# A change to a kernel

A Trainium2 kernel in raw Bass for eight cores. Each change is traced through the code before it is run; then its result is given, and at the end why.

## The inputs

From the reference program:

~~~python
kernel_name = 'mk_adaln_ffn_d2_seqx_r4_e9cbd0'
~~~

The reference program's inputs, by name, type and shape, before any split over the cores:

~~~text
x: float32 [64, 64, 1024]
cond_128: float32 [64, 128]
fside_S_0: float32 [64]
L0_cond_W0: float32 [128, 128]
L0_cond_b0: float32 [128]
L0_cond_W1: float32 [128, 128]
L0_cond_b1: float32 [128]
L0_cond_W2: float32 [128, 8]
L0_cond_b2: float32 [8]
L0_cond_weight: float32 [8, 64, 64, 1]
L0_cond_bias_k: float32 [8, 64]
L0_ffn_A: float32 [64, 16, 1024]
L0_ffn_B: float32 [64, 1024, 16]
L0_ffn_Wr: float32 [64, 1024]
L1_cond_weight: float32 [64, 16, 9]
L1_cond_c_weight: float32 [64, 128]
L1_ffn_qw: int32 [1024, 1024]
L1_ffn_sw: float32 []
L1_ffn_bias: float32 [1024]
~~~

## The kernel

This version passes the check below. Parts that the changes do not touch are left out, as marked.

~~~python
import numpy as np
import concourse.bass as bass
from concourse import mybir
from contextlib import ExitStack
NCORES = 8
def adaln_ffn_core(nc, x, xa, mlp, rowvec, mixk, wr, a1, an, b, q, conv_taps, sw, bias, out):
    f32, f32r, bf16, i32 = mybir.dt.float32, mybir.dt.float32r, mybir.dt.bfloat16, mybir.dt.int32
    ALU, ACT, AX = mybir.AluOpType, mybir.ActivationFunctionType, mybir.AxisListType
    P = 128
    T, _, L = x.shape
    NG, CG = 4, 16
    C = NG * CG
    BT = P // C
    NB = BT * T
    NK = rowvec.shape[1] // T - C // T
    ROWS = T * P
    E = HID = P
    LC = L // P
    KX = wr.shape[1] // LC
    JC = an.shape[0]
    R = JC * P // KX
    D = NO = L
    HALF = 512
    KH = JC // 2
    SCALING = 32.0 / R
    LOWEST = -3.4028234663852886e38
    PH = P // CG
    M = L // PH
    PAD = 4
    NQ = 2
    OG = C // NG
    assert M == P and PH * OG == P and BT == 2 and NB * C == ROWS == HALF and D == 2 * HALF and JC * P == 2 * HALF
    EMB, W0, B0, W1, B1, W2 = 0, NB, NB + HID, NB + HID + 1, NB + 2 * HID + 1, NB + 2 * HID + 2
    B2, FSIDE = 0, T * NK
    WK = 0
    CW = WK + C * NK
    OWN = CW + C
    DIAG = OWN + BT
    BIAS_K = DIAG + NK
    MIXK = BIAS_K + P
    with ExitStack() as ctx:
        base = -(-nc.sbuf_base // 64) * 64
        SIZE = {f32: 4, f32r: 4, i32: 4, bf16: 2}
        free = [base]
        def sb(name, shape, dt=f32, at=free):
            size = SIZE[dt]
            for n in shape[1:]:
                size *= n
            here = at[0]
            at[0] += -(-size // 32) * 32
            return nc.alloc_sbuf_tensor_at(name, shape, dt, offset=here)
        xb_at = [free[0]]
        xb = sb("xb", [P, T, L])
        xb_end = free[0]
        NRAW = 4
# ... lines 56 to 81 left out
        NLATE = 3
# ... lines 83 to 122 left out
        agg_w = sb("agg_w", [P, T, P], f32, xb_at)
        prod = sb("prod", [P, 2, C, NK], f32, xb_at)
        assert xb_at[0] <= xb_end
        bias_hi = sb("bias_hi", [P, T, P], f32r, stage_at)
        ones_r = sb("ones_r", [P, P], f32r, stage_at)
        assert stage_at[0] <= stage_end
        mlp_sb = sb("mlp_sb", [P, NB + 2 * HID + 2 + NK], f32, early_at)
        mixk_sb = sb("mixk_sb", [P, MIXK], f32, early_at)
        rowvec_sb = sb("rowvec_sb", [1, T * NK + C], f32, early_at)
        h_mlp = sb("h_mlp", [HID, 2, NB], f32, early_at)
        h_own = sb("h_own", [HID, T, P], f32, early_at)
        ones = sb("ones", [P, P], f32, early_at)
        l_max = sb("l_max", [P, T], f32, early_at)
        l_sum = sb("l_sum", [P, T], f32, early_at)
        l_inv = sb("l_inv", [P, T], f32, early_at)
        l_exp = sb("l_exp", [P, T, NK], f32, early_at)
        att = sb("att", [P, T, NK], f32, early_at)
        att_diag = sb("att_diag", [P, T, NK], f32, early_at)
        att_own = sb("att_own", [P, T], f32, early_at)
        agg_sum = sb("agg_sum", [P, 2, C], f32, early_at)
        rsw = sb("rsw", [P, KX], f32, early_at)
        warm = sb("warm", [P, 1], f32, early_at)
        assert early_at[0] <= b_hi_end
        s_pre = sb("s_pre", [P, T, KX], f32, early2_at)
        s_all = sb("s_all", [P, T, KX], f32, early2_at)
        best = sb("best", [P, T, 2, 8], f32, early2_at)
        e_sum = sb("e_sum", [P, T], f32, early2_at)
        e_inv = sb("e_inv", [P, T], f32, early2_at)
        gates = sb("gates", [P, T, P // KX, KX], f32, early2_at)
        stack2 = sb("stack2", [P, KX], f32, early2_at)
        ctx_own = sb("ctx_own", [NB, C], f32, early2_at)
        filler = sb("filler", [P, HALF], bf16, early2_at)
        assert early2_at[0] <= b_lo_end
        s_cut = prod[:, 0, :, :].rearrange("p c k -> p (c k)")[:, 0:T * KX].rearrange("p (t k) -> p t k", k=KX)
        s_rest = prod[:, 1, :, :].rearrange("p c k -> p (c k)")[:, 0:T * KX].rearrange("p (t k) -> p t k", k=KX)
        s_exp = prod[:, 0, :, :].rearrange("p c k -> p (c k)")[:, T * KX:2 * T * KX].rearrange("p (t k) -> p t k", k=KX)
        ctx_rows = nc.dram_tensor("ctx_rows", [NB, C], f32, kind="Internal").ap()
        x1_phases = nc.dram_tensor("x1_phases", [T, PH, P, M], f32, kind="Internal").ap()
        ps = ctx.enter_context(nc.psum_tensor("ps", [P, 8, HALF], f32))
        P0 = (0, 1, 2, 3)
        SC_T, SMALL, AGG_B = 4, 5, 7
        MLP, LOGITS, CTX = 0, 2 * NB, 2 * NB + T * NK
        P1 = (6, 7, 0, 1)
        S_PRE, SC, G_T = 0, T * KX, 6
        MIX = ((2, 3, 4, 5), (6, 7, 0, 1), (6, 7, 0, 1), (6, 7, 0, 1))
        X1 = (2, 3)
        Z = (4, 6)
        Y = (0, 1)
        def sem(name):
            return ctx.enter_context(nc.semaphore(name))
        mlp_in, rowvec_in, mixk_in = sem("mlp_in"), sem("rowvec_in"), sem("mixk_in")
        x_in = [sem(f"x_in{t}") for t in range(T)]
        wr_in, taps_in, bias_in = sem("wr_in"), sem("taps_in"), sem("bias_in")
        raw_in = [sem(f"raw_in{i}") for i in range(len(slots))]
        zeroed, consts, stack_sb, filler_sb = sem("zeroed"), sem("consts"), sem("stack_sb"), sem("filler_sb")
        hid_ps, hid_sb, h_own_sb, logits_ps = sem("hid_ps"), sem("hid_sb"), sem("h_own_sb"), sem("logits_ps")
        soft, soft_exp, att_sb, att_own_sb = sem("soft"), sem("soft_exp"), sem("att_sb"), sem("att_own_sb")
        x_hi_sb, x_lo_sb, x_bf_sb = sem("x_hi_sb"), sem("x_lo_sb"), sem("x_bf_sb")
        a0_hi_sb, a1_hi_sb, a0_lo_sb, a1_lo_sb = sem("a0_hi_sb"), sem("a1_hi_sb"), sem("a0_lo_sb"), sem("a1_lo_sb")
        step_ps, p_ps, p_hi_sb, p_lo_sb = sem("step_ps"), sem("p_ps"), sem("p_hi_sb"), sem("p_lo_sb")
        mix_step, agg_w_sb, agg_hi_sb, agg_lo_sb = sem("mix_step"), sem("agg_w_sb"), sem("agg_hi_sb"), sem("agg_lo_sb")
        agg_bf_sb = sem("agg_bf_sb")
        ones_r_sb, bias_hi_sb, bias_lo_sb = sem("ones_r_sb"), sem("bias_hi_sb"), sem("bias_lo_sb")
        bias_terms_sb, agg_b_ps, agg_b_sb = sem("bias_terms_sb"), sem("agg_b_ps"), sem("agg_b_sb")
        ctx_ps, ctx_sb, ctx_out, ctx_in = sem("ctx_ps"), sem("ctx_sb"), sem("ctx_out"), sem("ctx_in")
        wr_hi_sb, wr_lo_sb, rsw_sb, rs_sb = sem("wr_hi_sb"), sem("wr_lo_sb"), sem("rsw_sb"), sem("rs_sb")
        sc_t_ps, sc_t_sb, s_pre_ps, s_pre_sb, sc_ps = (sem("sc_t_ps"), sem("sc_t_sb"), sem("s_pre_ps"), sem("s_pre_sb"),
                                                       sem("sc_ps"))
# ... lines 191 to 203 left out
        LOADS = [(("xa", 0), 4), (("xa", 1), 5), (("xa", 2), 6), (("xa", 3), 7), (("xa", 4), 8), (("xa", 5), 9),
                 (("xa", 6), 10), (("xa", 7), 0), (("a1", 0), 1), (("a1", 1), 2), (("a1", 2), 3), (("a1", 3), 4),
                 (("an", 0), 5), (("an", 1), 6), (("an", 2), 7), (("an", 3), 8),
                 (("an", 4), 0), (("an", 5), 1), (("an", 6), 2), (("an", 7), 3)]
# ... lines 208 to 210 left out
        ORDER = [load for load, _ in LOADS]
        SLOT = dict(LOADS)
        SOURCE = {"xa": xa, "a1": a1, "an": an, "b": b, "q": q}
        def users(which, n):
            place = ORDER.index((which, n))
            return [load for load in ORDER[:place] if SLOT[load] == SLOT[which, n]]
        def raw_of(which, n):
            return slots[SLOT[which, n]]
        def raw_arrived(which, n):
            return raw_in[SLOT[which, n]], 16 * (len(users(which, n)) + 1)
        def a_lo_of(c):
            return a_lo[:, c, :]
        def a1_raw(c):
            return raw_of("a1", c // 2)[:, c % 2 * HALF:(c % 2 + 1) * HALF]
        def pair(t, half):
            at = MIX[t][2 * half]
            return ps[:, at:at + 2, :].rearrange("p k n -> p (k n)").rearrange("p (c u n) -> p c u n", u=2, n=P)
        block = ctx.enter_context(nc.Block())
        @block.sync
        def _(sp):
            def raw_free(which, n):
                if which == "xa":
                    sp.wait_ge(x_lo_sb, n + 1)
                    sp.wait_ge(a0_lo_sb, n + 1)
                elif which == "a1":
                    sp.wait_ge(a1_lo_sb, 2 * n + 2)
                elif which == "an":
                    sp.wait_ge(rs_sb, n + 1)
                elif which == "b":
                    sp.wait_ge(b_lo_sb, n + 1)
                else:
                    sp.wait_ge(q_sb, n + 1)
            def load(which, n):
                if users(which, n):
                    raw_free(*users(which, n)[-1])
                slot = SLOT[which, n]
                dst = slots[slot][:, :]
                sp.dma_start(dst.bitcast(i32) if which == "q" else dst, SOURCE[which][n, :, :]).then_inc(raw_in[slot], 16)
            sp.dma_start(mlp_sb[:, :], mlp).then_inc(mlp_in, 16)
            load("xa", 0)
            sp.dma_start(rowvec_sb[:, :], rowvec).then_inc(rowvec_in, 16)
            load("xa", 1)
            load("xa", 2)
            sp.dma_start(mixk_sb[:, :], mixk).then_inc(mixk_in, 16)
            load("xa", 3)
            load("xa", 4)
            sp.dma_start(wr_raw[:, :, :].rearrange("p c k -> p (c k)"), wr).then_inc(wr_in, 16)
            for c in range(5, LC):
                load("xa", c)
            for n in range(LC // 2):
                load("a1", n)
            for n in range(4):
                load("an", n)
            for n in range(3):
                load("b", n)
            sp.wait_ge(ctx_sb, 1)
            sp.dma_start(ctx_rows, ctx_own[:, :]).then_inc(ctx_out, 16)
            for n in range(4, JC):
                load("an", n)
            sp.wait_ge(ctx_out, 16)
            for n in range(3, 7):
                load("b", n)
            sp.wait_ge(sc_t_ps, 1)
            sp.dma_start(xb[:, 0, :], x[0, :, :]).then_inc(x_in[0], 16)
            sp.wait_ge(rsw_sb, 1)
            sp.wait_ge(agg_b_ps, 1)
            sp.dma_start(xb[:, 1, :], x[1, :, :]).then_inc(x_in[1], 16)
            sp.wait_ge(sc_ps, 1)
            sp.wait_ge(agg_lo_sb, T)
            sp.dma_start(xb[:, 2, :], x[2, :, :]).then_inc(x_in[2], 16)
            load("b", 7)
            sp.wait_ge(gates_sb, 1 + P // KX)
            sp.dma_start(xb[:, 3, :], x[3, :, :]).then_inc(x_in[3], 16)
            sp.dma_start(taps_raw[:, :, :, :].rearrange("p q g n -> p (q g n)"), conv_taps).then_inc(taps_in, 16)
            sp.dma_start(sw_bc[:, :], sw.broadcast_to([P, 1])).then_inc(bias_in, 16)
            sp.dma_start(bias_bc[:, :], bias.broadcast_to([P, NO])).then_inc(bias_in, 16)
            sp.dma_start(ctx_bc[:, :], ctx_rows.rearrange("(one b) o -> one (b o)", one=1)
                         .broadcast_to([P, NB * C])).then_inc(ctx_in, 16)
            for n in range(LC):
                load("q", n)
            def to_runs(t):
                sp.wait_ge(x1_ph_sb, 2 * (t + 1))
                sp.dma_start(x1_phases[t].rearrange("h r m -> r h m"), x1_ph[:, :, :]).then_inc(x1_phases_in[t], 16)
                if t == 0:
                    sp.wait_ge(runs_zeroed, 2)
                else:
                    sp.wait_ge(runs_lo_sb, BT * t)
                sp.wait_ge(x1_phases_in[t], 16)
                for lo, m0 in ((0, 1), (PAD, 0)):
                    sp.dma_start(runs[lo * CG:(lo + PAD) * CG, :, m0:m0 + M],
                                 x1_phases[t, PAD - lo:2 * PAD - lo, :, :].rearrange("h (c a) m -> (h c) a m", c=CG)).then_inc(runs_in[t], 16)
            def store(t):
                for h in range(2):
                    sp.wait_ge(y_sb, 2 * t + h + 1)
                    hs = slice(h * HALF, (h + 1) * HALF)
                    sp.dma_start(out[t, :, hs], xb[:, t, hs]).then_inc(y_out, 16)
# ... lines 307 to 312 left out
        def _(pool):
            pool.memset(ident[:, :], 0.0).then_inc(zeroed, 1)
            pool.wait_ge(zeroed, 1)
            pool.affine_select(out=ident[:, :], in_=ident[:, :], compare_op=ALU.not_equal, fill=1.0,
                               base=0, pattern=[[-1, P]], channel_multiplier=1).then_inc(consts, 1)
            pool.memset(ones[:, :], 1.0).then_inc(consts, 1)
            def hg_round(t, half):
                cs, ts = slice(half * KH, (half + 1) * KH), slice(t * P, (t + 1) * P)
                pool.wait_ge(hg_hi_sb, 2 * t + half + 1)
                pool.tensor_copy(hg_bf[:, cs, ts], hg_hi[:, cs, ts].bitcast(f32)).then_inc(hg_bf_sb, 1)
            def add_bias(t):
                pool.wait_ge(x1_sb, 2 * (t + 1))
                pool.tensor_tensor(xb[:, t, :], xb[:, t, :], bias_bc[:, :], ALU.add).then_inc(x1_bias, 1)
            pool.wait_ge(mixk_in, 16)
            pool.wait_ge(att_own_sb, 2)
            pool.tensor_tensor(bias_terms[:, :, :], mixk_sb[:, BIAS_K:BIAS_K + P].unsqueeze(1).broadcast_to([P, T, P]),
                               att_own[:, :].unsqueeze(2).broadcast_to([P, T, P]), ALU.mult).then_inc(bias_terms_sb, 1)
            pool.wait_ge(bias_in, 32)
            for t in range(T):
                for half in range(2):
                    hg_round(t, half)
                if t >= 1:
                    add_bias(t - 1)
            add_bias(T - 1)
        @block.scalar
        def _(act):
            act.wait_ge(consts, 1)
            act.activation(warm[:, :], ident[:, 0:1], ACT.Gelu)
            act.wait_ge(mlp_in, 16)
            for n, at in enumerate((B0, B1)):
                act.wait_ge(hid_ps, n + 1)
                act.activation(h_mlp[:, n, :], ps[:, SMALL, MLP + n * NB:MLP + (n + 1) * NB], ACT.Gelu,
                               bias=mlp_sb[:, at:at + 1]).then_inc(hid_sb, 1)
            def xa_lead(c):
                act.wait_ge(*raw_arrived("xa", c))
                act.activation(x_hi[:, c, :], raw_of("xa", c)[:, 0:ROWS], ACT.Copy).then_inc(x_hi_sb, 1)
                act.activation(a_hi[:, c, :], raw_of("xa", c)[:, ROWS:ROWS + HALF], ACT.Copy).then_inc(a0_hi_sb, 1)
                act.wait_ge(x_hi_sb, c + 1)
                act.activation(x_bf[:, c, :], x_hi[:, c, :].bitcast(f32), ACT.Copy).then_inc(x_bf_sb, 1)
            def a_lead(c):
                if c < LC - 1:
                    act.wait_ge(step_ps, c + 1)
                else:
                    act.wait_ge(p_ps, T)
                act.wait_ge(*raw_arrived("a1", c // 2))
                act.activation(a_hi[:, c, :], a1_raw(c), ACT.Copy).then_inc(a1_hi_sb, 1)
            def row_sum(n):
                act.wait_ge(*raw_arrived("an", n))
                act.activation(raw_of("an", n)[:, :], raw_of("an", n)[:, :], ACT.Copy,
                               accum_out=rs_t[:, n:n + 1]).then_inc(rs_sb, 1)
            def p_lead(half, t):
                act.wait_ge(p_ps, T * half + t + 1)
                act.activation(p_hi[:, t, half * HALF:(half + 1) * HALF], ps[:, (P0, P1)[half][t], :],
                               ACT.Copy).then_inc(p_hi_sb, 1)
            def agg_lead(t):
                act.wait_ge(agg_w_sb, t + 1)
                act.activation(agg_hl[:, t, 0, :], agg_w[:, t, :], ACT.Copy).then_inc(agg_hi_sb, 1)
                act.wait_ge(agg_hi_sb, t + 1)
                act.activation(agg_bf[:, t, :], agg_hl[:, t, 0, :].bitcast(f32), ACT.Copy).then_inc(agg_bf_sb, 1)
            def b_lead(n):
                act.wait_ge(*raw_arrived("b", n))
                if n == 0:
                    act.wait_ge(a1_lo_sb, LC)
                elif n <= 4:
                    act.wait_ge(rs_sb, n)
                if n >= JC - NLATE:
                    act.wait_ge(sc_ps, 1)
                act.activation(b_hi[:, n, :], raw_of("b", n)[:, :], ACT.Copy).then_inc(b_hi_sb, 1)
            def q_float(n):
                act.wait_ge(*raw_arrived("q", n))
                act.activation(q_hi[:, n, :], raw_of("q", n)[:, :].bitcast(i32), ACT.Copy).then_inc(q_sb, 1)
            def hg_lead(t, half):
                act.wait_ge(hg_sb, 2 * t + half + 1)
                act.activation(hg_hi[:, half * KH:(half + 1) * KH, t * P:(t + 1) * P], stage[:, half, :, :],
                               ACT.Copy).then_inc(hg_hi_sb, 1)
            def runs_lead(t):
                act.wait_ge(runs_in[t], 32)
                if t >= 1:
                    act.wait_ge(conv_ps, BT * t)
                for bt in range(BT):
                    gs = slice(bt * NG, (bt + 1) * NG)
                    act.activation(runs_hi[:, gs, :], runs[:, gs, :], ACT.Copy).then_inc(runs_hi_sb, 1)
            def z_lead(t):
                act.wait_ge(z_sb, BT * (t + 1))
                if t >= 2:
                    act.wait_ge(y_ps, 2 * (t - 1))
                for h in range(2):
                    hs = slice(h * PH // 2, (h + 1) * PH // 2)
                    act.activation(z_hi[t % 2][:, hs, :], z[:, hs, :], ACT.Copy).then_inc(z_hi_sb, 1)
            act.activation(warm[:, :], ident[:, 0:1], ACT.Exp)
            xa_lead(0)
            xa_lead(1)
            xa_lead(2)
            xa_lead(3)
            act.wait_ge(soft, 2)
            act.activation(l_exp[:, :, :], l_exp[:, :, :], ACT.Exp).then_inc(soft_exp, 1)
            xa_lead(4)
            act.wait_ge(wr_in, 16)
            act.activation(wr_parts[:, :, 0:KX], wr_raw[:, :, :], ACT.Copy).then_inc(wr_hi_sb, 1)
            xa_lead(5)
            xa_lead(6)
            act.wait_ge(ctx_ps, 1)
            act.activation(ctx_own[:, :], ps[0:NB, SMALL, CTX:CTX + C], ACT.Copy).then_inc(ctx_sb, 1)
            xa_lead(7)
            act.wait_ge(consts, 2)
            act.activation(ones_r[:, :], ones[:, :], ACT.Copy).then_inc(ones_r_sb, 1)
            act.wait_ge(bias_terms_sb, 1)
            act.activation(bias_hi[:, :, :], bias_terms[:, :, :], ACT.Copy).then_inc(bias_hi_sb, 1)
            a_lead(0)
            a_lead(1)
            a_lead(2)
            agg_lead(0)
            a_lead(3)
            a_lead(4)
            agg_lead(1)
            act.wait_ge(agg_b_ps, 1)
            act.activation(agg_b[:, :, :].rearrange("p t n -> p (t n)"), ps[:, AGG_B, :], ACT.Copy).then_inc(agg_b_sb, 1)
            a_lead(5)
            row_sum(0)
            agg_lead(2)
            row_sum(1)
            a_lead(6)
            row_sum(2)
            agg_lead(3)
            act.wait_ge(sc_t_ps, 1)
            act.activation(sc_t[:, :], ps[:, SC_T, :], ACT.Copy).then_inc(sc_t_sb, 1)
            row_sum(3)
            a_lead(7)
            for t in range(T):
# ... lines 442 to 457 left out
            act.wait_ge(g_t_ps, 1)
            act.activation(g_t[:, :], ps[:, G_T, :], ACT.Copy).then_inc(g_t_sb, 1)
            b_lead(6)
            hg_lead(0, 0)
# ... lines 462 to 467 left out
            act.wait_ge(taps_in, 16)
            act.activation(taps[:, :, :, 0, :], taps_raw[:, :, :, :], ACT.Copy).then_inc(taps_hi_sb, 1)
            act.wait_ge(taps_hi_sb, 1)
            act.activation(taps_bf[:, :, :, :], taps[:, :, :, 0, :].bitcast(f32), ACT.Copy).then_inc(taps_bf_sb, 1)
            act.wait_ge(p_ps, 2 * T)
            act.wait_ge(h_ps, 8)
# ... lines 474 to 484 left out
        def _(dve):
            dve.memset(filler[:, :], 1.0).then_inc(filler_sb, 1)
            dve.wait_ge(consts, 1)
            dve.tensor_tensor(stack2[:, :], ident[:, 0:KX], ident[:, KX:2 * KX], ALU.add).then_inc(stack_sb, 1)
            def xa_rest(c):
                dve.wait_ge(x_hi_sb, c + 1)
                dve.tensor_tensor(x_lo[:, c, :], raw_of("xa", c)[:, 0:ROWS], x_hi[:, c, :].bitcast(f32),
                                  ALU.subtract).then_inc(x_lo_sb, 1)
                dve.wait_ge(a0_hi_sb, c + 1)
                dve.tensor_tensor(a_lo_of(c), raw_of("xa", c)[:, ROWS:ROWS + HALF], a_hi[:, c, :].bitcast(f32),
                                  ALU.subtract).then_inc(a0_lo_sb, 1)
            def a_rest(c):
                dve.wait_ge(a1_hi_sb, c + 1)
                dve.tensor_tensor(a_lo_of(c), a1_raw(c), a_hi[:, c, :].bitcast(f32), ALU.subtract).then_inc(a1_lo_sb, 1)
            def mix_terms(t):
                kernels = mixk_sb[:, WK:WK + C * NK].rearrange("p (o k) -> p o k", k=NK)
                dve.tensor_tensor(prod[:, t % 2, :, :], kernels, att[:, t, :].unsqueeze(1).broadcast_to([P, C, NK]),
                                  ALU.mult).then_inc(mix_step, 1)
            def mix_sum(t):
                dve.wait_ge(mix_step, 2 * t + 1)
                dve.tensor_reduce(agg_sum[:, t % 2, :], prod[:, t % 2, :, :], AX.X, ALU.add).then_inc(mix_step, 1)
                dve.wait_ge(mix_step, 2 * t + 2)
                dve.tensor_tensor(agg_w[:, t, :].rearrange("p (c b g) -> p c b g", b=BT, g=NG),
                                  agg_sum[:, t % 2, :].rearrange("p (c g) -> p c g", g=NG).unsqueeze(2).broadcast_to([P, CG, BT, NG]),
                                  mixk_sb[:, OWN:OWN + BT].unsqueeze(1).unsqueeze(3).broadcast_to([P, CG, BT, NG]),
                                  ALU.mult).then_inc(agg_w_sb, 1)
            def agg_rest(t):
                dve.wait_ge(agg_hi_sb, t + 1)
                dve.tensor_tensor(agg_hl[:, t, 1, :], agg_w[:, t, :], agg_hl[:, t, 0, :].bitcast(f32),
                                  ALU.subtract).then_inc(agg_lo_sb, 1)
            def p_rest(half, t):
                ks = slice(half * HALF, (half + 1) * HALF)
                dve.wait_ge(p_hi_sb, T * half + t + 1)
                dve.tensor_tensor(p_lo[:, t, ks], ps[:, (P0, P1)[half][t], :], p_hi[:, t, ks].bitcast(f32),
                                  ALU.subtract).then_inc(p_lo_sb, 1)
            def gated_sum(t):
# ... lines 521 to 533 left out
            def gated(t):
                ts = slice(t * P, (t + 1) * P)
                for half in range(2):
                    dve.wait_ge(h_sum, 2 * t + half + 1)
                    dve.tensor_tensor(stage[:, half, :, :], stage[:, half, :, :],
                                      g_t[:, ts].unsqueeze(1).broadcast_to([P, KH, P]), ALU.mult).then_inc(hg_sb, 1)
            def hg_rest(t):
                for half in range(2):
                    cs, ts = slice(half * KH, (half + 1) * KH), slice(t * P, (t + 1) * P)
                    dve.wait_ge(hg_hi_sb, 2 * t + half + 1)
                    dve.tensor_tensor(hg_lo[:, cs, ts], stage[:, half, :, :], hg_hi[:, cs, ts].bitcast(f32),
                                      ALU.subtract).then_inc(hg_lo_sb, 1)
            def b_rest(n):
                dve.wait_ge(b_hi_sb, n + 1)
                if n == JC - NLATE:
                    dve.wait_ge(g_t_ps, 1)
                dve.tensor_tensor(b_lo[:, n, :], raw_of("b", n)[:, :], b_hi[:, n, :].bitcast(f32),
                                  ALU.subtract).then_inc(b_lo_sb, 1)
            def x1_half(t, h):
                xs = xb[:, t, h * HALF:(h + 1) * HALF]
                dve.wait_ge(x1_ps, 2 * t + h + 1)
                dve.wait_ge(x_in[t], 16)
                if t >= 1 and h == 0:
                    dve.wait_ge(x1_phases_in[t - 1], 16)
                dve.scalar_tensor_tensor(out=x1_ph[:, :, h * HALF // PH:(h + 1) * HALF // PH].rearrange("p h m -> p m h"),
                                         in0=ps[:, X1[h], :].rearrange("p (m h) -> p m h", h=PH), scalar=SCALING,
                                         in1=xs.rearrange("p (m h) -> p m h", h=PH),
                                         op0=ALU.mult, op1=ALU.add).then_inc(x1_ph_sb, 1)
                dve.scalar_tensor_tensor(out=xs, in0=ps[:, X1[h], :], scalar=SCALING, in1=xs,
                                         op0=ALU.mult, op1=ALU.add).then_inc(x1_sb, 1)
            def runs_rest(t):
                for bt in range(BT):
                    gs = slice(bt * NG, (bt + 1) * NG)
                    dve.wait_ge(runs_hi_sb, BT * t + bt + 1)
                    dve.tensor_tensor(runs_lo[:, gs, :], runs[:, gs, :], runs_hi[:, gs, :].bitcast(f32),
                                      ALU.subtract).then_inc(runs_lo_sb, 1)
            def z_sum(t):
                for bt in range(BT):
                    n = BT * t + bt
                    parts = ps[:, Z[bt]:Z[bt] + 2, :].rearrange("p k n -> p (k n)").rearrange(
                        "p (g q h o) -> p q g h o", g=NG, q=2, h=PH)
                    zs = z[:, :, :].rearrange("p h (o b g) -> p b g h o", b=BT, g=NG)[:, bt, :, :, :]
                    add = ctx_bc[:, n * C:(n + 1) * C].rearrange("p (g o) -> p g o", g=NG).unsqueeze(2).broadcast_to(
                        [P, NG, PH, OG])
                    dve.wait_ge(conv_ps, n + 1)
                    if t >= 1 and bt == 0:
                        dve.wait_ge(z_hi_sb, 2 * t)
                    dve.tensor_tensor(zs, parts[:, 0, :, :, :], add, ALU.add).then_inc(z_step, 1)
                    dve.wait_ge(z_step, n + 1)
                    dve.tensor_tensor(zs, parts[:, 1, :, :, :], zs, ALU.add).then_inc(z_sb, 1)
            def z_rest(t):
                for h in range(2):
                    hs = slice(h * PH // 2, (h + 1) * PH // 2)
                    dve.wait_ge(z_hi_sb, 2 * t + h + 1)
                    dve.tensor_tensor(z_lo[t % 2][:, hs, :], z[:, hs, :], z_hi[t % 2][:, hs, :].bitcast(f32),
                                      ALU.subtract).then_inc(z_lo_sb, 1)
            def result(t):
                dve.wait_ge(x1_bias, t + 1)
                for h in range(2):
                    xs = xb[:, t, h * HALF:(h + 1) * HALF]
                    dve.wait_ge(y_ps, 2 * t + h + 1)
                    dve.scalar_tensor_tensor(out=xs, in0=ps[:, Y[h], :], scalar=sw_bc[:, 0:1], in1=xs,
                                             op0=ALU.mult, op1=ALU.add).then_inc(y_sb, 1)
            dve.wait_ge(hid_sb, 2)
            for t in range(T):
                dve.tensor_copy(h_own[:, t, :].rearrange("p (c b g) -> p c b g", b=BT, g=NG),
                                h_mlp[:, 1, t * BT:(t + 1) * BT].unsqueeze(1).unsqueeze(3).broadcast_to([HID, CG, BT, NG])
                                ).then_inc(h_own_sb, 1)
            xa_rest(0)
            xa_rest(1)
            xa_rest(2)
            logits = ps[:, SMALL, LOGITS:LOGITS + T * NK].rearrange("p (t k) -> p t k", k=NK)
            dve.wait_ge(logits_ps, 1)
            dve.tensor_reduce(l_max[:, :], logits, AX.X, ALU.max).then_inc(soft, 1)
            dve.wait_ge(soft, 1)
            dve.tensor_tensor(l_exp[:, :, :], logits, l_max[:, :].unsqueeze(2).broadcast_to([P, T, NK]),
                              ALU.subtract).then_inc(soft, 1)
            xa_rest(3)
            xa_rest(4)
            dve.wait_ge(soft_exp, 1)
            dve.tensor_reduce(l_sum[:, :], l_exp[:, :, :], AX.X, ALU.add).then_inc(soft, 1)
            dve.wait_ge(soft, 3)
            dve.reciprocal(l_inv[:, :], l_sum[:, :]).then_inc(soft, 1)
            dve.wait_ge(soft, 4)
            dve.tensor_tensor(att[:, :, :], l_exp[:, :, :], l_inv[:, :].unsqueeze(2).broadcast_to([P, T, NK]),
                              ALU.mult).then_inc(att_sb, 1)
            dve.wait_ge(mixk_in, 16)
            dve.wait_ge(att_sb, 1)
            dve.tensor_tensor(att_diag[:, :, :], att[:, :, :],
                              mixk_sb[:, DIAG:DIAG + NK].unsqueeze(1).broadcast_to([P, T, NK]), ALU.mult).then_inc(att_own_sb, 1)
            xa_rest(5)
            dve.wait_ge(att_own_sb, 1)
            dve.tensor_reduce(att_own[:, :], att_diag[:, :, :], AX.X, ALU.add).then_inc(att_own_sb, 1)
            dve.wait_ge(wr_hi_sb, 1)
            dve.tensor_tensor(wr_parts[:, :, KX:2 * KX], wr_raw[:, :, :], wr_parts[:, :, 0:KX].bitcast(f32),
                              ALU.subtract).then_inc(wr_lo_sb, 1)
            xa_rest(6)
            mix_terms(0)
            xa_rest(7)
            mix_sum(0)
            mix_terms(1)
            dve.wait_ge(bias_hi_sb, 1)
            dve.tensor_tensor(bias_lo[:, :, :], bias_terms[:, :, :], bias_hi[:, :, :].bitcast(f32), ALU.subtract).then_inc(bias_lo_sb, 1)
            a_rest(0)
# ... lines 638 to 655 left out
            dve.wait_ge(s_pre_ps, 1)
            dve.tensor_copy(s_pre[:, :, :], ps[:, SMALL, S_PRE:S_PRE + T * KX].rearrange("p (t k) -> p t k", k=KX)).then_inc(s_pre_sb, 1)
            a_rest(7)
            p_rest(0, 2)
            p_rest(0, 3)
            b_rest(0)
            dve.wait_ge(sc_ps, 1)
            dve.tensor_copy(s_all[:, :, :], ps[:, SMALL, SC:SC + T * KX].rearrange("p (t k) -> p t k", k=KX)).then_inc(gate_step, 1)
            dve.wait_ge(gate_step, 1)
            for t in range(T):
# ... lines 666 to 751 left out
        def _(pe):
            def keep_clock(n):
                for _ in range(n):
                    pe.matmul(ps[:, P1[0], :], filler[:, 0:P], filler[:, :], start=True, stop=True)
            def hidden_part(bank, c, t, part, first, final):
                w, v = (x_hi, x_lo, x_bf)[part], a_lo_of(c) if part == 2 else a_hi[:, c, :]
                return pe.matmul(ps[:, bank, :], w[:, c, t * P:(t + 1) * P], v,
                                 start=(first and part == 0), stop=(final and part == 2))
            def step(c):
                for part in range(3):
                    if part == 0:
                        pe.wait_ge(a0_hi_sb, c + 1)
                    elif part == 1:
                        pe.wait_ge(x_lo_sb, c + 1)
                    else:
                        pe.wait_ge(x_bf_sb, c + 1)
                        pe.wait_ge(a0_lo_sb, c + 1)
                    for t in range(T):
                        last = hidden_part(P0[t], c, t, part, c == 0, c == LC - 1)
                        if c == LC - 1 and part == 2:
                            last.then_inc(p_ps, 1)
                if c < LC - 1:
                    last.then_inc(step_ps, 1)
            def rest_of(t, chunks):
                for c in chunks:
                    if t == 0:
                        pe.wait_ge(a1_lo_sb, c + 1)
                    for part in range(3):
                        last = hidden_part(P1[t], c, t, part, c == 0, c == LC - 1)
                if chunks[-1] == LC - 1:
                    last.then_inc(p_ps, 1)
            def scores_t(c):
                for part, v in enumerate((x_hi, x_lo)):
                    last = pe.matmul(ps[:, SC_T, :], wr_parts[:, c, :], v[:, c, :],
                                     start=(c == 0 and part == 0), stop=(c == LC - 1 and part == 1))
                if c == LC - 1:
                    last.then_inc(sc_t_ps, 1)
            def mixed(t):
                for n in range(JC):
                    at = n % 2 * 2 * P
                    bank = MIX[t][n // 2]
                    ks = slice(n * P, (n + 1) * P)
                    pe.matmul(ps[:, bank, at:at + 2 * P], p_hi[:, t, ks], agg_hl[:, t, :, :].rearrange("p u n -> p (u n)"),
                              start=True, stop=False)
                    last = pe.matmul(ps[:, bank, at:at + P], p_lo[:, t, ks], agg_bf[:, t, :], start=False, stop=True)
                    if n % 2 == 1:
                        last.then_inc(h_ps, 1)
            def project(t):
                ts = slice(t * P, (t + 1) * P)
                def lead(h, c):
                    hs = slice(h * HALF, (h + 1) * HALF)
                    pe.matmul(ps[:, X1[h], :], hg_hi[:, c, ts], b_hi[:, c, hs], start=(c == 0), stop=False)
                    pe.matmul(ps[:, X1[h], :], hg_lo[:, c, ts], b_hi[:, c, hs], start=False, stop=False)
                def rest(h, c):
                    hs = slice(h * HALF, (h + 1) * HALF)
                    return pe.matmul(ps[:, X1[h], :], hg_bf[:, c, ts], b_lo[:, c, hs], start=False, stop=(c == JC - 1))
                for h in range(2):
                    if t >= 1:
# ... lines 810 to 830 left out
            def convolve(t):
                for bt in range(BT):
# ... lines 833 to 835 left out
                    def lead(g, s):
                        at = g % 2 * 2 * P
                        return pe.matmul(ps[:, Z[bt] + g // 2, at:at + 2 * P], runs_hi[:, bt * NG + g, s:s + M],
                                         taps[:, s, g, :, :].rearrange("p u n -> p (u n)"), start=(s == 0), stop=(s == NQ - 1))
                    def rest(g, s):
                        at = g % 2 * 2 * P
                        pe.matmul(ps[:, Z[bt] + g // 2, at:at + P], runs_lo[:, bt * NG + g, s:s + M], taps_bf[:, s, g, :],
                                  start=False, stop=False)
                    for pair_of in ((0, 2), (1, 3)):
                        for g in pair_of:
                            lead(g, 0)
                        for g in pair_of:
                            for s in range(NQ):
                                rest(g, s)
                        for g in pair_of:
                            last = lead(g, 1)
                    last.then_inc(conv_ps, 1)
            def quantized(t):
                for h in range(2):
                    hs = slice(h * HALF, (h + 1) * HALF)
                    if t >= 1:
                        pe.wait_ge(y_sb, 2 * (t - 1) + h + 1)
                    for c in range(LC):
                        if h == 0 and c % (LC // 2) == 0:
                            pe.wait_ge(z_lo_sb, 2 * t + c // (LC // 2) + 1)
                        for part, w in enumerate((z_hi[t % 2], z_lo[t % 2])):
                            last = pe.matmul(ps[:, Y[h], :], w[:, c, :], q_hi[:, c, hs],
                                             start=(c == 0 and part == 0), stop=(c == LC - 1 and part == 1))
                    last.then_inc(y_ps, 1)
            pe.wait_ge(filler_sb, 1)
            keep_clock(5)
            pe.wait_ge(mlp_in, 16)
            pe.matmul(ps[:, SMALL, MLP:MLP + NB], mlp_sb[:, W0:W0 + HID], mlp_sb[:, EMB:EMB + NB], start=True, stop=True).then_inc(hid_ps, 1)
            pe.wait_ge(hid_sb, 1)
            pe.matmul(ps[:, SMALL, MLP + NB:MLP + 2 * NB], mlp_sb[:, W1:W1 + HID], h_mlp[:, 0, :], start=True, stop=True).then_inc(hid_ps, 1)
            keep_clock(6)
            step(0)
            step(1)
            pe.wait_ge(consts, 2)
            pe.wait_ge(rowvec_in, 16)
            pe.wait_ge(hid_sb, 2)
            pe.matmul(ps[:, SMALL, LOGITS:LOGITS + T * NK], ones[0:1, :], rowvec_sb[:, B2:B2 + T * NK], start=True, stop=False)
            for t in range(T):
                at = LOGITS + t * NK
                pe.wait_ge(h_own_sb, t + 1)
                last = pe.matmul(ps[:, SMALL, at:at + NK], h_own[:, t, :], mlp_sb[:, W2:W2 + NK], start=False, stop=(t == T - 1))
            last.then_inc(logits_ps, 1)
            step(2)
            step(3)
            pe.wait_ge(mixk_in, 16)
            pe.matmul(ps[0:NB, SMALL, CTX:CTX + C], mlp_sb[:, EMB:EMB + NB], mixk_sb[:, CW:CW + C], start=True, stop=False)
            pe.matmul(ps[0:NB, SMALL, CTX:CTX + C], ones[0:1, 0:NB], rowvec_sb[:, FSIDE:FSIDE + C], start=False, stop=True).then_inc(ctx_ps, 1)
            step(4)
            step(5)
            pe.wait_ge(ones_r_sb, 1)
            pe.wait_ge(bias_hi_sb, 1)
            pe.matmul(ps[:, AGG_B, :], ones_r[:, :], bias_hi[:, :, :].rearrange("p t n -> p (t n)"), start=True, stop=False)
            pe.wait_ge(bias_lo_sb, 1)
            pe.matmul(ps[:, AGG_B, :], ones_r[:, :], bias_lo[:, :, :].rearrange("p t n -> p (t n)"),
                      start=False, stop=True).then_inc(agg_b_ps, 1)
            pe.wait_ge(wr_lo_sb, 1)
            for c in range(4):
                scores_t(c)
            step(6)
            for c in range(4, LC):
                pe.wait_ge(x_lo_sb, c + 1)
                scores_t(c)
            step(7)
            pe.wait_ge(stack_sb, 1)
            pe.wait_ge(sc_t_sb, 1)
            pe.wait_ge(hid_sb, 2)
            pe.wait_ge(soft, 2)
            pe.wait_ge(ctx_sb, 1)
            for t in range(T):
                last = pe.matmul(ps[:, SMALL, S_PRE + t * KX:S_PRE + (t + 1) * KX], sc_t[:, t * P:(t + 1) * P], stack2[:, :], start=True, stop=True)
            last.then_inc(s_pre_ps, 1)
            rest_of(0, range(0, LC // 2))
            pe.wait_ge(agg_b_sb, 1)
# ... lines 914 to 916 left out
            for t in range(T):
                at = SC + t * KX
                pe.matmul(ps[:, SMALL, at:at + KX], agg_w[:, t, :], s_pre[:, t, :], start=True, stop=False)
                last = pe.matmul(ps[:, SMALL, at:at + KX], agg_b[:, t, :], rsw[:, :], start=False, stop=True)
            last.then_inc(sc_ps, 1)
            rest_of(0, range(LC // 2, LC))
# ... lines 923 to 957 left out
def kernel(x, cond_128, fside_S_0, L0_cond_W0, L0_cond_b0, L0_cond_W1, L0_cond_b1, L0_cond_W2, L0_cond_b2,
# ... lines 959 to 962 left out
    P = 128
    x = np.asarray(x)
    batches, C, L = x.shape
    NB = batches // NCORES
    T = NB * C // P
    LC = L // P
    cond = np.asarray(cond_128)
    A, B, Wr, q = np.asarray(L0_ffn_A), np.asarray(L0_ffn_B), np.asarray(L0_ffn_Wr), np.asarray(L1_ffn_qw)
    KX, R, D = A.shape
    JC = KX * R // P
    NK = L0_cond_bias_k.shape[0]
    HALF = JC * P // 2
    an = A.transpose(1, 0, 2).reshape(JC * P, L)
    at = an.reshape(2, HALF, LC, P).transpose(0, 2, 3, 1)
    a1 = at[1].reshape(LC // 2, 2, P, HALF).transpose(0, 2, 1, 3).reshape(LC // 2, P, 2 * HALF)
    b = B.transpose(2, 0, 1).reshape(JC, P, D)
    wr = Wr.reshape(KX, LC, P).transpose(2, 1, 0).reshape(P, LC * KX)
    PH = L // P
    qt = q.reshape(q.shape[0], P, PH).transpose(2, 1, 0)
    w = np.asarray(L1_cond_weight)
    CO, CG, TAPS = w.shape
    NG, BT = C // CG, P // C
    wk = np.asarray(L0_cond_weight).reshape(NK, NG, CG, NG, CG).transpose(4, 3, 2, 1, 0)
    wk = np.broadcast_to(wk[:, None], (CG, BT, NG, CG, NG, NK)).reshape(P, C * NK)
    own = np.zeros((CG, BT, NG, BT), np.float32)
    diag = np.zeros((CG, BT, NG, NK), np.float32)
    bias_rows = np.zeros((CG, BT, NG, CG, BT, NG), np.float32)
    for bt in range(BT):
        own[:, bt, :, bt] = 1
        for k in range(NK):
            diag[k, bt, 0, k] = 1
            bias_rows[k, bt, 0, :, bt, :] = np.asarray(L0_cond_bias_k)[k].reshape(NG, CG).T
    mixk = np.concatenate([wk, np.asarray(L1_cond_c_weight).T, own.reshape(P, BT), diag.reshape(P, NK),
                           bias_rows.reshape(P, P)], 1)
    rowvec = np.concatenate([np.tile(np.asarray(L0_cond_b2), T), np.asarray(fside_S_0)])[None, :]
# ... lines 998 to 1002 left out
    shared = {"rowvec": rowvec, "mixk": mixk, "wr": wr, "a1": a1, "an": an.reshape(JC, P, L), "b": b, "q": qt,
              "conv_taps": bands, "sw": np.asarray(L1_ffn_sw).reshape(1, 1), "bias": np.asarray(L1_ffn_bias)[None, :]}
    shared = {name: np.ascontiguousarray(v) for name, v in shared.items()}
    inputs = []
    for core in range(NCORES):
        mine = slice(core * NB, (core + 1) * NB)
        mlp = np.concatenate([cond[mine].T, np.asarray(L0_cond_W0), np.asarray(L0_cond_b0)[:, None],
                              np.asarray(L0_cond_W1), np.asarray(L0_cond_b1)[:, None], np.asarray(L0_cond_W2)], 1)
        rows = x[mine].reshape(T, BT, NG, CG, L).transpose(0, 3, 1, 2, 4).reshape(T * P, L)
        xa = np.concatenate([rows.T.reshape(LC, P, T * P), at[0]], 2)
        inputs.append({"x": np.ascontiguousarray(rows.reshape(T, P, L)), "xa": np.ascontiguousarray(xa),
                       "mlp": np.ascontiguousarray(mlp), **shared})
    nc = bacc.Bacc("TRN2", target_bir_lowering=False)
    aps = {name: nc.dram_tensor(name, v.shape, mybir.dt.from_np(v.dtype), kind="ExternalInput").ap()
           for name, v in inputs[0].items()}
    out = nc.dram_tensor("out", (T, P, L), mybir.dt.float32, kind="ExternalOutput").ap()
    adaln_ffn_core(nc, out=out, **aps)
    res = run_bass_kernel_spmd(nc, inputs, core_ids=list(range(NCORES)))
    return np.concatenate([r["out"].reshape(T, CG, BT, NG, L).transpose(0, 2, 3, 1, 4).reshape(NB, C, L) for r in res.results], 0)
~~~

## The check

Each version is built for the chip and then run in the instruction-level simulator with its race detector on. The run must end, and the outputs must be finite and agree with the reference within bounds. A version can fail by a data race, a semaphore race, a deadlock, NaN or inf, wrong values, a read of memory that it has not written, or a refusal by the build. The simulator fills memory that was never written with NaN and refuses most reads of bytes that still belong to an earlier tile. The race detector takes semaphore waits and drains, with what follows from them, as order. Queue order serves between TensorE's matmuls and transposes, except in the row-tile case below; on another engine it does not order a compute instruction's write after an earlier compute instruction's read, whatever the distance. It also counts as data races, when nothing orders them, two engines on one PSUM bank and 32-partition quadrant, reads included; two matmuls from different row tiles of one tiling mode into one bank and quadrant; and two Pool instructions in which different Q7 cores both read or both write the same 16 partitions, the cores being counted from each operand's start partition. A wait on an engine's compute instruction covers its earlier compute instructions. Most reads of SBUF or PSUM bytes last written under another tensor's name are refused, padding included.

## Change 1, to the kernel above

~~~diff
--- before.py
+++ after.py
@@ -246,10 +246,10 @@
                 slot = SLOT[which, n]
                 dst = slots[slot][:, :]
                 sp.dma_start(dst.bitcast(i32) if which == "q" else dst, SOURCE[which][n, :, :]).then_inc(raw_in[slot], 16)
+            load("xa", 0)
             sp.dma_start(mlp_sb[:, :], mlp).then_inc(mlp_in, 16)
-            load("xa", 0)
+            load("xa", 1)
             sp.dma_start(rowvec_sb[:, :], rowvec).then_inc(rowvec_in, 16)
-            load("xa", 1)
             load("xa", 2)
             sp.dma_start(mixk_sb[:, :], mixk).then_inc(mixk_in, 16)
             load("xa", 3)
@@ -338,11 +338,11 @@
         def _(act):
             act.wait_ge(consts, 1)
             act.activation(warm[:, :], ident[:, 0:1], ACT.Gelu)
-            act.wait_ge(mlp_in, 16)
-            for n, at in enumerate((B0, B1)):
+            def hidden(n):
+                act.wait_ge(mlp_in, 16)
                 act.wait_ge(hid_ps, n + 1)
                 act.activation(h_mlp[:, n, :], ps[:, SMALL, MLP + n * NB:MLP + (n + 1) * NB], ACT.Gelu,
-                               bias=mlp_sb[:, at:at + 1]).then_inc(hid_sb, 1)
+                               bias=mlp_sb[:, (B0, B1)[n]:(B0, B1)[n] + 1]).then_inc(hid_sb, 1)
             def xa_lead(c):
                 act.wait_ge(*raw_arrived("xa", c))
                 act.activation(x_hi[:, c, :], raw_of("xa", c)[:, 0:ROWS], ACT.Copy).then_inc(x_hi_sb, 1)
@@ -399,10 +399,12 @@
                 for h in range(2):
                     hs = slice(h * PH // 2, (h + 1) * PH // 2)
                     act.activation(z_hi[t % 2][:, hs, :], z[:, hs, :], ACT.Copy).then_inc(z_hi_sb, 1)
+            xa_lead(0)
+            hidden(0)
+            xa_lead(1)
+            hidden(1)
+            xa_lead(2)
             act.activation(warm[:, :], ident[:, 0:1], ACT.Exp)
-            xa_lead(0)
-            xa_lead(1)
-            xa_lead(2)
             xa_lead(3)
             act.wait_ge(soft, 2)
             act.activation(l_exp[:, :, :], l_exp[:, :, :], ACT.Exp).then_inc(soft_exp, 1)
@@ -594,21 +596,21 @@
                     dve.wait_ge(y_ps, 2 * t + h + 1)
                     dve.scalar_tensor_tensor(out=xs, in0=ps[:, Y[h], :], scalar=sw_bc[:, 0:1], in1=xs,
                                              op0=ALU.mult, op1=ALU.add).then_inc(y_sb, 1)
+            xa_rest(0)
+            xa_rest(1)
             dve.wait_ge(hid_sb, 2)
             for t in range(T):
                 dve.tensor_copy(h_own[:, t, :].rearrange("p (c b g) -> p c b g", b=BT, g=NG),
                                 h_mlp[:, 1, t * BT:(t + 1) * BT].unsqueeze(1).unsqueeze(3).broadcast_to([HID, CG, BT, NG])
                                 ).then_inc(h_own_sb, 1)
-            xa_rest(0)
-            xa_rest(1)
             xa_rest(2)
+            xa_rest(3)
             logits = ps[:, SMALL, LOGITS:LOGITS + T * NK].rearrange("p (t k) -> p t k", k=NK)
             dve.wait_ge(logits_ps, 1)
             dve.tensor_reduce(l_max[:, :], logits, AX.X, ALU.max).then_inc(soft, 1)
             dve.wait_ge(soft, 1)
             dve.tensor_tensor(l_exp[:, :, :], logits, l_max[:, :].unsqueeze(2).broadcast_to([P, T, NK]),
                               ALU.subtract).then_inc(soft, 1)
-            xa_rest(3)
             xa_rest(4)
             dve.wait_ge(soft_exp, 1)
             dve.tensor_reduce(l_sum[:, :], l_exp[:, :, :], AX.X, ALU.add).then_inc(soft, 1)
@@ -863,14 +865,14 @@
                                              start=(c == 0 and part == 0), stop=(c == LC - 1 and part == 1))
                     last.then_inc(y_ps, 1)
             pe.wait_ge(filler_sb, 1)
-            keep_clock(5)
+            keep_clock(9)
+            step(0)
             pe.wait_ge(mlp_in, 16)
             pe.matmul(ps[:, SMALL, MLP:MLP + NB], mlp_sb[:, W0:W0 + HID], mlp_sb[:, EMB:EMB + NB], start=True, stop=True).then_inc(hid_ps, 1)
+            step(1)
             pe.wait_ge(hid_sb, 1)
             pe.matmul(ps[:, SMALL, MLP + NB:MLP + 2 * NB], mlp_sb[:, W1:W1 + HID], h_mlp[:, 0, :], start=True, stop=True).then_inc(hid_ps, 1)
-            keep_clock(6)
-            step(0)
-            step(1)
+            step(2)
             pe.wait_ge(consts, 2)
             pe.wait_ge(rowvec_in, 16)
             pe.wait_ge(hid_sb, 2)
@@ -880,7 +882,6 @@
                 pe.wait_ge(h_own_sb, t + 1)
                 last = pe.matmul(ps[:, SMALL, at:at + NK], h_own[:, t, :], mlp_sb[:, W2:W2 + NK], start=False, stop=(t == T - 1))
             last.then_inc(logits_ps, 1)
-            step(2)
             step(3)
             pe.wait_ge(mixk_in, 16)
             pe.matmul(ps[0:NB, SMALL, CTX:CTX + C], mlp_sb[:, EMB:EMB + NB], mixk_sb[:, CW:CW + C], start=True, stop=False)
~~~

### Trace

1. Hunks in order.
   - SP queue: the first loads become `xa 0`, `mlp_sb`, `xa 1`, `rowvec_sb`, `xa 2`. This touches raw_in, mlp_in and rowvec_in.
   - ACT: the gelu loop becomes `hidden(n)`, which reads bank SMALL = 5 and `mlp_sb` and writes `h_mlp`.
   - ACT order: xa_lead(0), hidden(0), xa_lead(1), hidden(1), xa_lead(2), warm Exp, xa_lead(3).
   - DVE: xa_rest(0) and xa_rest(1) go before `wait_ge(hid_sb, 2)`; xa_rest(3) goes before the logits reads.
   - PE: keep_clock(9), step(0), hidden matmul 0, step(1), hidden matmul 1, step(2), logits, step(3), CTX matmuls. keep_clock(6) is gone.

2. SP loads. Does the reorder change any count? `xa 0..6` use slots 4 to 10, each with no earlier user, so `users` is empty and each waits for 16. mlp_in and rowvec_in have one DMA each. Each semaphore's own sequence is unchanged.

3. ACT `hidden`. For n=0 the bias column is B0 and for n=1 it is B1, as before. mlp_in is waited for in each call. `hid_ps >= n+1` precedes each bank 5 read, so the indices and values are kept.

4. Could the new interleaving deadlock?
   - PE step(0) needs a0_hi 1, x_lo 1, x_bf 1 and a0_lo 1. ACT xa_lead(0) and DVE xa_rest(0) now head their queues, so it runs.
   - Hidden matmul 0 gives hid_ps 1, and ACT hidden(0) gives hid_sb 1. ACT xa_lead(1) and DVE xa_rest(1) feed step(1).
   - PE passes hid_sb >= 1 and hid_ps becomes 2. ACT hidden(1) gives hid_sb 2.
   - DVE passes hid_sb 2 and writes four `h_own` slices. xa_lead(2) and xa_rest(2) feed step(2), and then come the logits.
   - DVE xa_rest(3) needs only ACT xa_lead(3), which stands before `act.wait_ge(soft, 2)`. DVE then meets logits_ps 1, raises soft to 2, and ACT goes on. No cycle appears.

5. Bank 5 between PE and ACT early on. Hidden matmul 1 writes bank 5 after hid_sb >= 1, which covers ACT's first read. The logits matmuls follow hid_sb >= 2, which covers the second. Steps 0 to 2 write P0 banks 0 to 3, and keep_clock writes bank 6, so nothing else is there.

6. Bank 5 between PE and DVE after the logits. DVE reads it twice, once in `tensor_reduce(l_max[:, :], logits, ...)` and once in the subtract into l_exp, giving soft 1 and 2. Both span all 128 partitions, quadrant 0 included. The next PE write there is `pe.matmul(ps[0:NB, SMALL, CTX:CTX + C], ...)` on partitions 0 to 7, quadrant 0. What makes PE wait for the DVE reads?
   - Between `last.then_inc(logits_ps, 1)` and the CTX matmul, PE runs step(3) and `pe.wait_ge(mixk_in, 16)`. mixk_in comes from a DMA.
   - step(3) waits for a0_hi 4, x_lo 4, x_bf 4 and a0_lo 4.
   - Before the change, the fourth increments of x_lo and a0_lo came from xa_rest(3), placed after both logits reads. A wait on a compute instruction covers its engine's earlier compute instructions, so x_lo >= 4 put the CTX write after the reads.
   - Now xa_rest(3) stands before `dve.wait_ge(logits_ps, 1)`. x_lo 4 and a0_lo 4 can be reached before either logits read begins.
   - a0_hi 4 and x_bf 4 come from ACT xa_lead(3), ahead of `act.wait_ge(soft, 2)`, so they carry nothing about soft.

7. Does any later wait close it? `pe.wait_ge(soft, 2)` stands before the S_PRE matmuls, far after CTX. step(4), with x_lo 5, also follows CTX. Nothing closes the pair. LOGITS and CTX columns are disjoint, but the Trainium skill's PSUM page makes the hazard bank × quadrant, whatever the columns: a TensorE write beside a VectorE read collides there. On a run, PE may still be streaming step(3) while DVE reads; the missing order remains on every schedule.

8. Remaining places. ACT's CTX read follows its own soft >= 2 wait and ctx_ps, so it is ordered after both the DVE reads and the PE writes. `h_own` reads keep h_own_sb t+1. The two `warm` writes stay on ACT and no printed line reads them. The slot 0 reuse by `xa 7` has no earlier user. The partly left-out routines come after this region.

9. Weighing. Values and progress hold up, with no deadlock and no unwritten read. The fault is the lost edge from DVE's logits reads to PE's CTX matmul in bank 5, quadrant 0. It is certain as a missing order, so the race detector should report a data race, in the form of a PSUM bank conflict.

Verdict before the run: it fails with a data race (chance of passing: 4 in 100).

### Result

The version failed with a data race.

~~~text
PsumBankConflict: PSUM bank conflict (core 0): DVE READ(ps) and the earlier PE WRITE(ps) both use PSUM bank 5, partitions 0-31, and nothing orders them: the earlier instruction is PE instruction #65 and engine DVE is only synchronized with PE instructions through #52.
Prior Instruction I-1024 :  PE Matmult wait:S[mixk_in]>=16 out=[dt.float32@ps_set+2608:[[4096, 8], [1, 64]]] in=[dt.float32@mixk_sb_108_set+512:[[714, 128], [1, 64]], dt.float32@mlp_sb_107_set:[[274, 128], [1, 8]]] start_tensor_calc=True stop_tensor_calc=False tile_size=(128, 32) tile_position=(0, 0) 
Current Instruction I-558 : DVE TensorReduce wait:S[logits_ps]>=1 out=[dt.float32@l_max_113_set:[[4, 128], [1, 4]]] in=[dt.float32@ps_set+2576:[[4096, 128], [8, 4], [1, 8]]] op=AluOpType.max axis=AxisListType.X  update:S[soft]++1
~~~

## Trying a fix

Step 6 found this fault. The message's prior write, PE #65, is the first CTX matmul (partitions 0-31, bank 5). DVE's `l_max` reduce knows PE only through #52, the last logits matmul; step(3)'s twelve matmuls lie between. The CTX matmul needs a wait for `soft` 2, which counts both logits reads.

~~~diff
--- before.py
+++ after.py
@@ -884,4 +884,5 @@
             last.then_inc(logits_ps, 1)
             step(3)
+            pe.wait_ge(soft, 2)
             pe.wait_ge(mixk_in, 16)
             pe.matmul(ps[0:NB, SMALL, CTX:CTX + C], mlp_sb[:, EMB:EMB + NB], mixk_sb[:, CW:CW + C], start=True, stop=False)
~~~

The new wait puts the CTX write after both logits reads. DVE reaches them after `xa_rest(3)`, which needs only ACT's `xa_lead(3)`, ahead of ACT's own `soft` wait, and `logits_ps` is raised before PE waits, so no cycle forms. The third `soft` increment follows the two counted ones through ACT and `soft_exp`, so the count is safe. What remains is a hidden fault that leans on the old order in left-out lines. Chance of passing: 94 in 100.

The patched version passed the check.

The run confirms that `soft` 2 before the CTX matmuls supplies the missing order and that no second fault was behind it; the patched version was not run on a chip. It cures the fault and keeps every hunk. It holds back only the CTX pair: `step(4)` begins with a wait for `a0_hi_sb` 5, which ACT raises in `xa_lead(4)`, after its own wait for `soft` 2, so its matmuls already followed both logits reads. Putting the CTX pair after `step(4)`, whose `x_lo_sb` 5 covers both reads, would also order it.

## Why change 1 failed

The PSUM page of the Trainium skill supplies the deciding rule: two engines on one bank × quadrant collide, whatever the columns. In the passing kernel `xa_rest(3)` stood after both logits reads, so the waits in `step(3)` on `x_lo_sb` and `a0_lo_sb` protected them.

A chip has the same hazard: a true overlap raises `PSUM_COLLISION` and can corrupt the reads. The matmuls of `step(3)` in between make overlap a matter of timing (not run).

The trace in hindsight. Step 6 decided it, and step 7 ruled out a later wait that would close the pair. Step 4 is false in "now head their queues": ACT first runs `act.wait_ge(consts, 1)` and the Gelu `warm` activation, and DVE first runs the filler memset, its own `consts` wait and the `stack2` add. Those depend only on Pool, so its conclusion of no cycle stands, and the patched version ran to its end. The results settle the ordering doubt; they do not show how often the accesses overlap on a chip.

To carry over. When a producer's work is moved ahead of a PSUM access on its engine, check each wait of another engine on that producer's semaphore: it may have been the only order between the access and that engine's next access to the same bank and quadrant, even at disjoint columns.
